# A change to a kernel

A Trainium2 kernel in raw Bass. Each change is traced through the code before it is run; then its result is given, and at the end why.

## The inputs

The reference program's inputs, by name, type and shape:

~~~text
x: int32 [16, 256]
itok_BS_0_15: int32 [16, 256]
itok_BS_0_3: int32 [16, 256]
itok_BS_0_9999: int32 [16, 256]
itok_BS_0_2047: int32 [16, 256]
fside_BS_age_tau: float32 [16, 256]
fside_BS_delays_tau: float32 [16, 256]
L0_tok_word_table: float32 [8000, 192]
L0_tok_modalities_table: float32 [16, 192]
L0_tok_seg_table: float32 [4, 192]
L0_tok_npi_table: float32 [2500, 192]
L0_tok_posi_table: float32 [512, 192]
L0_tok_age_w: float32 [1, 191]
L0_tok_age_b: float32 [191]
L0_tok_age_w0: float32 [1, 1]
L0_tok_age_b0: float32 [1]
L0_tok_delay_w: float32 [1, 191]
L0_tok_delay_b: float32 [191]
L0_tok_delay_w0: float32 [1, 1]
L0_tok_delay_b0: float32 [1]
L0_tok_ln_gamma: float32 [192]
L0_tok_ln_beta: float32 [192]
L0_attn_qkv_w: float32 [576, 192]
L0_attn_qkv_b: float32 [576]
L0_attn_out_w: float32 [192, 192]
L0_attn_out_b: float32 [192]
L0_attn_rel_pos_emb: float32 [33, 16]
L0_ffn_fc1_w: float32 [768, 192]
L0_ffn_fc1_b: float32 [768]
L0_ffn_fc2_w: float32 [192, 768]
L0_ffn_fc2_b: float32 [192]
L0_ffn_gate_pair: float32 [6, 2, 192]
L0_ffn_atom_in_w: float32 [5, 768, 192]
L0_ffn_atom_in_b: float32 [5, 768]
L0_ffn_atom_out_w: float32 [5, 192, 768]
L0_ffn_atom_out_b: float32 [5, 192]
L0_ffn_balance_bias: float32 [6, 2]
~~~

## The kernel

This version passes the check below. Parts that the changes do not touch are left out, as marked.

~~~python
import concourse.bass as bass
from concourse import mybir
from contextlib import ExitStack
F32 = mybir.dt.float32
F32R = mybir.dt.float32r
I32 = mybir.dt.int32
ALU = mybir.AluOpType
ACT = mybir.ActivationFunctionType
AX = mybir.AxisListType
B, T, D = 16, 256, 192
P = 128
TC = T // P
TILES = B * TC
NH, HD = 12, 16
HG = 4
GRP = NH // HG
ROW = P // HG
REL = 16
NREL = 2 * REL + 1
BLK = 16
NEAR = 3 * BLK
EXT = NEAR + BLK - 1
BPT = P // BLK
KEYS = T + P + 2 * BLK
REL_AT = [BLK + P, BLK]
SHARED = 2 * 2 * NH * T
NEAR_AT = P
HID = 768
HT = HID // P
NTAB = 5
TABLE_ROWS = [8000, 16, 4, 2500, 512]
NCLS, NATOM = 6, 5
SCALE = -HD ** -0.5
EPS_EMB, EPS_LN, EPS_NORM = 1e-12, 1e-5, 1e-12
TURN = 6.283185307179586
TURN_HI = 6.28125
TURN_LO = TURN - TURN_HI
ROUND = 12582912.0
HALF_TURN = 3.1415925
BIG = 3.0e38
STACK = 3 * ROW
MASK = -(1 << 12)
DVE_COPIES = 3
LAST = D - P
class Chain:
    def __init__(self, eng, sem):
        self.eng, self.sem, self.n, self.past = eng, sem, 0, 0
    def __call__(self, instruction):
        instruction.then_inc(self.sem, 1)
        self.n += 1
        self.eng.wait_ge(self.sem, self.past + self.n)
    def loop(self, i, steps):
        self.n0, self.steps, self.past = self.n, steps, i * steps
    def done(self, iterations):
        assert self.n - self.n0 == self.steps, (self.n - self.n0, self.steps)
        self.n, self.past = self.n0 + iterations * self.steps, 0
def wait(eng, sem, value):
    if not isinstance(value, int) or value > 0:
        eng.wait_ge(sem, value)
def wait_alone(eng, sem, value, passed):
    if not isinstance(value, int):
        eng.wait_ge(sem, value)
        eng.sem_inc(passed, 1)
    elif value > 0:
        eng.wait_ge(sem, value)
def tower(nc, io):
    with ExitStack() as ctx:
        def sb(name, shape, dt=F32):
            return ctx.enter_context(nc.sbuf_tensor(name, shape, dt))
        def sem(name):
            return ctx.enter_context(nc.semaphore(name))
        h = sb("h", [P, TILES, D])
        bn6 = sb("bn6", [P, TILES, 6])
        mean = sb("mean", [P, TILES])
        rstd = sb("rstd", [P, TILES])
        st = sb("st", [P, 4, TILES])
        ident = sb("ident", [P, P])
        xn = sb("xn", [P, TC, D])
        xT = sb("xT", [P, 2, T])
        ids = sb("ids", [P, NTAB, TILES], I32)
        idf = sb("idf", [P, 2, NTAB, TILES])
        idx = sb("idx", [P, NTAB, TILES], I32)
        idx_now = sb("idx_now", [P, 2, NTAB, TC], I32)
        tau = sb("tau", [P, 2, TILES])
        with ExitStack() as before:
            shared = before.enter_context(nc.sbuf_tensor("shared", [P, SHARED], F32))
        operands = ctx.enter_context(
            nc.sbuf_tensor("operands", [P, SHARED], F32R))
        n_emb = 2 * TC * (NTAB + 2) * D
        emb = shared[:, 0:n_emb].rearrange("p (r c j d) -> p r c j d", r=2, c=TC, j=NTAB + 2)
        angle = shared[:, n_emb:n_emb + 2 * TC * D].rearrange("p (c w d) -> p c w d", c=TC, w=2)
        turns = shared[:, n_emb + 2 * TC * D:n_emb + 4 * TC * D]\
            .rearrange("p (c w d) -> p c w d", c=TC, w=2)
        at = n_emb + 4 * TC * D
        t2v_w, t2v_b = (shared[:, at + x * D:at + (x + 2) * D].rearrange("p (w d) -> p w d", w=2)
                        for x in (0, 2))
        gamma, beta = (shared[:, at + x * D:at + (x + 1) * D] for x in (4, 5))
        g_sel = sb("g_sel", [P, 2, NH, ROW])
        g_blk = sb("g_blk", [P, 2, NH])
        rel_hd = sb("rel_hd", [P, 2, NREL])
        span = sb("span", [P, 2])
        wq_n = sb("wq_n", [P, 2, D + 1])
        wq = sb("wq", [P, 2, NH * ROW])
# ... lines 104 to 139 left out
        NB = NCLS * B
        clsT = sb("clsT", [P, 2, NCLS, B])
        hcls = sb("hcls", [NB, D])
        bout = sb("bout", [P, 2, 2, NCLS])
        gate = sb("gate", [P, 2, NCLS, 2])
        bal = sb("bal", [P, 2, NCLS])
        ones = sb("ones", [P, P])
        taken = [0]
        def late_part(*shape):
            n = 1
            for x in shape:
                n *= x
            part = shared[:, taken[0]:taken[0] + n]
            taken[0] += n
            names = "abcd"[:len(shape)]
            return part.rearrange(f"p ({' '.join(names)}) -> p {' '.join(names)}",
                                  **dict(zip(names, shape)))
# ... lines 157 to 166 left out
        first = late_part(NCLS, B)
        cand = late_part(2, 2, NCLS, B)
        ycT = sb("ycT", [P, 2, NB])
        psum = ctx.enter_context(nc.psum_tensor("psum", [P, 8, 512], F32))
        scratch = nc.dram_tensor("rel_terms", [GRP, TC, P, EXT * HG], F32).ap()
        s = {n: sem(n) for n in (
            "ids_in", "time_in", "norm_in", "attn_in", "ffn_in", "gate_in", "wout_in", "win_in",
            "dve_chain", "pool_chain", "dve_passed", "pool_passed", "sp_passed", "idx_ok", "idx_staged", "emb_free", "angles",
            "sines", "h_ready", "deviation", "zeroed",
            "g_ready", "wq_psum", "wq_ready", "wk_ready", "relbd_ready", "ind_ready", "q_parts", "pT_act", "pT_dve", "inverse",
            "xn_ready", "xT_psum", "xT_ready", "qk_psum", "qk_ready", "r_psum",
            "r_ready", "v_psum", "v_ready", "v1_ready", "s_psum", "s_min", "p_ready", "pT_psum",
            "o_psum", "o_ready", "oT_ready", "out_psum", "h2_ready",
            "f_psum", "f_ready", "y_psum", "y_ready", "stored", "cls_in",
            "sq_ready", "norms_psum", "root", "root_ready", "gates", "exps", "weights",
            "hid_psum", "hid_ready", "cand_psum", "cand_ready", "yc_psum", "yc_ready")}
        gathered = [sem("gathered_even"), sem("gathered_odd")]
        r_stored = [sem(f"r_stored{g}") for g in range(GRP)]
        rel_in = [sem(f"rel_in{g}") for g in range(GRP)]
        N_RD = 16 * BPT
        q_in = [sem(f"q_in{k}") for k in range(HG)]
        k_in = [sem(f"k_in{k}") for k in range(HG)]
        N_ATTN = 12
        R_SLOTS = (5, 6, 10)
        QK = {7: 0, 9: 1, 11: 2, 1: 3, 2: 4, 3: 5}
        QK_OF = [("q", 0), ("k", 0), ("k", 1), ("k", 2), ("q", 1), ("q", 2)]
        block = ctx.enter_context(nc.Block())
        S0, T0, OB, XB, QB, RB = 0, 2, 4, 5, 6, 7
        def phase_b(eng, slot, before_loop=None):
            def body(b, r, now, before, ahead, ahead2):
                for k in range(NH):
                    slot(b, r, k, now, before, ahead, ahead2)
            body(-2, 0, False, False, False, True)
            body(-1, 1, False, False, True, True)
            body(0, 0, True, False, True, True)
            with eng.Fori(0, B // 2 - 2) as i:
                if before_loop:
                    before_loop(i)
                for r in range(2):
                    body(2 * i + r + 1, 1 - r, True, True, True, True)
            if before_loop:
                before_loop(None)
            body(B - 3, 1, True, True, True, True)
            body(B - 2, 0, True, True, True, False)
            body(B - 1, 1, True, True, False, False)
            body(B, 0, False, True, False, False)
        def copied(eng, b, k):
            if k < 0:
                b, k = b - 1, k + NH
            n, m = k // DVE_COPIES, k % DVE_COPIES
            if m == DVE_COPIES - 1:
                wait(eng, s["pT_dve"], b * (NH // DVE_COPIES) + n + 1)
            else:
                wait(eng, s["pT_act"], b * (NH - NH // DVE_COPIES) + n * (DVE_COPIES - 1) + m + 1)
        def phase_c(prepare, main, eng):
            prepare(0)
            for b in range(2):
                main(b, b)
                prepare(b + 1)
            with eng.Fori(1, B // 2 - 1) as i:
                for r in range(2):
                    main(2 * i + r, r)
                    prepare(2 * i + r + 1)
            main(B - 2, 0)
            prepare(B - 1)
            main(B - 1, 1)
        @block.sync
        def _(sp):
            def load(dst, name, sm):
                sp.dma_start(dst, io[name]).then_inc(s[sm], 16)
            load(ids[:, :, :], "ids", "ids_in")
            load(tau[:, :, :], "tau", "time_in")
            load(t2v_w[:, :, :], "t2v_w", "time_in")
            load(t2v_b[:, :, :], "t2v_b", "time_in")
            load(gamma[:, :], "gamma", "norm_in")
            load(beta[:, :], "beta", "norm_in")
            for dst, name in ((ident[:, :], "ident"), (g_sel[:, :, :, :], "g_sel"),
                              (g_blk[:, :, :], "g_blk"), (rel_hd[:, :, :], "rel_hd"),
                              (wq_n[:, :, :], "wq_n"), (wk_d[:, :, :], "wk"), (wv[:, :, :], "wv"),
                              (wo[:, :, :], "wo"), (rel32[:, :], "rel32"), (hmask[:, :], "hmask"),
                              (q_mask[:, :], "q_mask"), (k_ind[:, :], "k_ind"),
                              ):
                load(dst, name, "attn_in")
            load(b2[:, :], "b2", "ffn_in")
            for dst, name in ((bout[:, :, :, :], "bout"), (gate[:, :, :, :], "gate"),
                              (bal[:, :, :], "bal"), (ones[:, :], "ones")):
                load(dst, name, "gate_in")
            def store_terms(b, g):
                wait_alone(sp, s["r_ready"], b * GRP + g + 1, s["sp_passed"])
                wait_alone(sp, rel_in[g], b * N_RD, s["sp_passed"])
                sp.dma_start(scratch[g].rearrange("c p e -> p c e"), r_sb[:, g, :, :])\
                    .then_inc(r_stored[g], 16)
            def windows(b, g):
                wait_alone(sp, r_stored[g], (b + 1) * 16, s["sp_passed"])
                wait_alone(sp, s["s_min"], (b - 1) * NH + HG * (g + 1), s["sp_passed"])
                for a in range(BPT):
                    rows = bass.AP(
                        tensor=scratch.tensor,
                        offset=(g * TC * P + a * BLK) * EXT * HG + (BLK - 1) * HG,
                        ap=[[(EXT - 1) * HG, BLK], [P * EXT * HG, TC], [1, NEAR * HG]])
                    at = NEAR_AT + a * BLK
                    sp.dma_start(rel[a * BLK:(a + 1) * BLK, g, :, at:at + NEAR, :], rows)\
                        .then_inc(rel_in[g], 16)
# ... lines 270 to 289 left out
            with sp.Fori(0, B) as b:
                wait_alone(sp, s["y_ready"], b + 1, s["sp_passed"])
                sp.dma_start(out[bass.ds(b, 1), :, :, :].rearrange("b p c d -> p (b c) d"),
                             h[:, bass.ds(b * TC, TC), :]).then_inc(s["stored"], 16)
            sp.wait_ge(s["stored"], 16 * B)
            sp.wait_ge(s["yc_ready"], 1)
# ... lines 296 to 300 left out
        def _(pool):
            chain = Chain(pool, s["pool_chain"])
            chain(pool.memset(near[:, :], 0.0))
            pool.sem_inc(s["zeroed"], 1)
            chain(pool.memset(v1[:, :, :, :], 1.0))
            chain(pool.memset(wk[:, :, :, :], 0.0))
            chain(pool.memset(xT[LAST:P, 1, :], 0.0))
            chain(pool.memset(clsT[LAST:P, 1, :, :], 0.0))
            chain(pool.memset(xT[LAST:LAST + 1, 1, :], 1.0))
            chain(pool.memset(clsT[LAST:LAST + 1, 1, :, :], 1.0))
            pool.sem_inc(s["zeroed"], 1)
            tables = [io["word"], io["modal"], io["seg"], io["npi"], io["posi"]]
            pool.wait_ge(s["idx_ok"], 1)
            with pool.Fori(0, B // 2) as i:
                for r in range(2):
                    b = 2 * i + r
                    wait_alone(pool, s["emb_free"], b + 1, s["pool_passed"])
                    pool.tensor_copy(idx_now[:, r, :, :], idx[:, :, bass.ds(b * TC, TC)])\
                        .then_inc(s["idx_staged"], 1)
                    wait_alone(pool, s["idx_staged"], b + 1, s["pool_passed"])
                    for c in range(TC):
                        for j in range(NTAB):
                            pool.indirect_dma_start(
                                out=emb[:, r, c, j, :], out_offset=None, in_=tables[j],
                                in_offset=bass.IndirectOffsetOnAxis(
                                    ap=idx_now[:, r, j, c:c + 1], axis=0))\
                                .then_inc(gathered[r], 16)
            def stack(b, r, side, parts, rows):
                wait_alone(pool, s["s_psum"], (b - 1) * NH, s["pool_passed"])
                for k in range(HG):
                    for n, part in enumerate(parts):
                        pool.dma_start(side[n * ROW:n * ROW + rows, r, :, k, :],
                                       part[k * ROW:k * ROW + rows, :, :].bitcast(F32R))\
                            .then_inc(k_in[k] if side is sK else q_in[k], 16)
            def stack_parts(b, r):
                wait_alone(pool, s["qk_ready"], b * len(QK) + QK_OF.index(("k", GRP - 1)) + 1,
                           s["pool_passed"])
                stack(b, r, sK, (k_hi, k_lo, k_hi), HD)
                wait_alone(pool, s["q_parts"], b + 1, s["pool_passed"])
                stack(b, r, sQ, (q_hi, q_hi, q_lo), ROW)
            def values(b):
                pool.wait_ge(s["v_ready"], b + 1)
                wait_alone(pool, s["o_psum"], b * GRP, s["pool_passed"])
                pool.tensor_copy(v1[:, :, :, 0:HD],
                                 v_new[:, :, :].rearrange("p c (h d) -> p c h d", d=HD))\
                    .then_inc(s["v1_ready"], 1)
            pool.wait_ge(s["ind_ready"], 1)
            for b in range(2):
                stack_parts(b, b)
                values(b)
            with pool.Fori(1, B // 2) as i:
                for r in range(2):
                    stack_parts(2 * i + r, r)
                    values(2 * i + r)
        @block.scalar
        def _(act):
            act.preload_act_table(ACT.Sin)
            with act.Fori(0, B // 2) as i:
                for r in range(2):
                    b = 2 * i + r
                    act.wait_ge(s["angles"], b + 1)
                    act.activation(emb[:, r, :, NTAB:NTAB + 2, D - 1:D], angle[:, :, :, D - 1:D],
                                   ACT.Copy)
                    act.activation(emb[:, r, :, NTAB:NTAB + 2, 0:D - 1],
                                   angle[:, :, :, 0:D - 1], ACT.Sin).then_inc(s["sines"], 1)
            def root(k):
                act.wait_ge(s["root"], k)
                act.activation(st[:, 1, :], st[:, 0, :], ACT.Sqrt).then_inc(s["root_ready"], 1)
            root(1)
            root(2)
            act.preload_act_table(ACT.Exp)
            act.wait_ge(s["attn_in"], 16 * N_ATTN)
            act.wait_ge(s["h_ready"], B)
            for r in range(2):
# ... lines 375 to 377 left out
            last.then_inc(s["ind_ready"], 1)
            def slot(b, r, k, now, before, ahead, ahead2):
                n = k + 2
                if now if n < NH else ahead:
                    unit, g, hg = b * NH + n, (n % NH) // HG, n % HG
                    act.wait_ge(s["s_min"], unit + 1)
                    wait(act, s["pT_psum"], unit - 1)
                    for c in range(TC):
                        ins = act.activation(prob[:, n % 2, c, :], ssum[:, n % 2, c, :], ACT.Exp,
# ... lines 387 to 389 left out
                if now and k % DVE_COPIES < DVE_COPIES - 1:
                    act.wait_ge(s["pT_psum"], b * NH + k + 1)
                    wait(act, s["o_psum"], (b - 1) * GRP + k // HG + 1)
                    act.activation(pT[:, k // HG, k % HG, :, :]
                                   .rearrange("p s t -> p (s t)"), psum[:, T0 + k % 2, :],
                                   ACT.Copy).then_inc(s["pT_act"], 1)
                if ahead2 and k == 6:
                    u = b + 2
# ... lines 398 to 418 left out
            def outputs(b, g):
                act.wait_ge(s["o_psum"], b * GRP + g + 1)
                wait(act, s["oT_ready"], b * GRP + g)
                act.activation(o_sb[:, :], psum[:, OB, 0:T], ACT.Copy).then_inc(s["o_ready"], 1)
# ... lines 423 to 425 left out
            def transposed(b):
                act.wait_ge(s["xT_psum"], B + b + 1)
                act.activation(xT[:, 0, :], psum[:, 6, 0:T], ACT.Copy)
                act.activation(xT[0:LAST, 1, :], psum[0:LAST, 6, T:2 * T], ACT.Copy)\
                    .then_inc(s["xT_ready"], 1)
            def gelus(b, r):
                for j in range(3):
                    act.wait_ge(s["f_psum"], b * 3 + j + 1)
                    if j == 0:
                        wait(act, s["y_psum"], b - 1)
                    act.activation(gT[:, r, 2 * j:2 * j + 2, :].rearrange("p n t -> p (n t)"),
                                   psum[:, 3 * r + j, :], ACT.Gelu).then_inc(s["f_ready"], 1)
# ... lines 438 to 451 left out
        def _(dve):
            chain = Chain(dve, s["dve_chain"])
            dve.wait_ge(s["ids_in"], 16)
            chain(dve.tensor_copy(idf[:, 0, :, :], ids[:, :, :]))
            for j, rows in enumerate(TABLE_ROWS):
                last = dve.tensor_scalar(idf[:, 1, j, :], idf[:, 0, j, :], 0.0, float(rows),
                                         ALU.is_lt, ALU.mult)
            chain(last)
            chain(dve.tensor_tensor(idf[:, 0, :, :], idf[:, 0, :, :], idf[:, 1, :, :], ALU.add))
            for j, rows in enumerate(TABLE_ROWS):
                last = dve.tensor_scalar(idf[:, 1, j, :], idf[:, 0, j, :], 0.0, float(rows - 1),
                                         ALU.max, ALU.min)
            chain(last)
            dve.tensor_copy(idx[:, :, :], idf[:, 1, :, :]).then_inc(s["idx_ok"], 1)
            dve.sem_inc(s["emb_free"], 2)
            dve.wait_ge(s["time_in"], 48)
            body = chain
            with dve.Fori(0, B // 2) as i:
                chain.loop(i, 2 * 6)
                for r in range(2):
                    b = 2 * i + r
                    if r:
                        dve.wait_ge(s["sines"], b)
                    for c in range(TC):
                        for w in range(2):
                            last = dve.scalar_tensor_tensor(
                                angle[:, c, w, :], t2v_w[:, w, :],
                                tau[:, w, bass.ds(b * TC + c, 1)], t2v_b[:, w, :],
                                ALU.mult, ALU.add)
# ... lines 481 to 484 left out
                    chain(dve.tensor_scalar(n, a, 1.0 / TURN, ROUND, ALU.mult, ALU.add))
                    chain(dve.tensor_scalar(n, n, ROUND, None, ALU.subtract))
                    chain(dve.scalar_tensor_tensor(a, n, -TURN_HI, a, ALU.mult, ALU.add))
                    chain(dve.scalar_tensor_tensor(a, n, -TURN_LO, a, ALU.mult, ALU.add))
                    dve.tensor_scalar(a, a, HALF_TURN, -HALF_TURN, ALU.min, ALU.max)\
                        .then_inc(s["angles"], 1)
                    dve.wait_ge(s["sines"], b + 1)
                    dve.wait_ge(gathered[r], (i + 1) * 16 * TC * NTAB)
                    rows = h[:, bass.ds(b * TC, TC), :]
                    chain(dve.tensor_reduce(rows, emb[:, r, :, :, :]
                                            .rearrange("p c j d -> p c d j"), AX.X, ALU.add))
                    for c in range(TC):
                        last = dve.bn_stats(bn6[:, bass.ds(b * TC + c, 1), :],
                                            h[:, bass.ds(b * TC + c, 1), :])
                    last.then_inc(s["emb_free"], 1)
            chain.done(B // 2)
            dve.wait_ge(s["emb_free"], B + 2)
            def deviations(eps, k):
                m0, m1 = bn6[:, :, 1], bn6[:, :, 4]
                v0, v1_ = bn6[:, :, 2], bn6[:, :, 5]
                dve.tensor_tensor(st[:, 2, :], m0, m1, ALU.subtract)
                dve.tensor_tensor(st[:, 3, :], v0, v1_, ALU.add)
                chain(dve.tensor_tensor(mean[:, :], m0, m1, ALU.add))
                chain(dve.tensor_tensor(st[:, 2, :], st[:, 2, :], st[:, 2, :], ALU.mult))
                chain(dve.tensor_scalar(st[:, 3, :], st[:, 3, :], 1.0 / D, eps,
                                        ALU.mult, ALU.add))
                dve.tensor_scalar(mean[:, :], mean[:, :], 0.5, None, ALU.mult)
                chain(dve.scalar_tensor_tensor(st[:, 0, :], st[:, 2, :], 0.25, st[:, 3, :],
                                               ALU.mult, ALU.add))
                dve.sem_inc(s["root"], 1)
                dve.wait_ge(s["root_ready"], k)
                chain(dve.reciprocal(st[:, 2, :], st[:, 1, :]))
                chain(dve.tensor_tensor(st[:, 3, :], st[:, 2, :], st[:, 2, :], ALU.mult))
                chain(dve.tensor_tensor(st[:, 3, :], st[:, 3, :], st[:, 0, :], ALU.mult))
                chain(dve.tensor_scalar(st[:, 3, :], st[:, 3, :], -0.5, 1.5, ALU.mult, ALU.add))
                chain(dve.tensor_tensor(rstd[:, :], st[:, 3, :], st[:, 2, :], ALU.mult))
            def normalise(dst, b):
                for c in range(TC):
                    tile = bass.ds(b * TC + c, 1)
                    last = dve.tensor_scalar(dst[c], h[:, tile, :], mean[:, tile],
                                             rstd[:, tile], ALU.subtract, ALU.mult)
                return last
            deviations(EPS_EMB, 1)
            dve.wait_ge(s["norm_in"], 32)
            with dve.Fori(0, B) as b:
                chain.loop(b, 3)
                rows = h[:, bass.ds(b * TC, TC), :]
                chain(normalise([h[:, bass.ds(b * TC + c, 1), :] for c in range(TC)], b))
                chain(dve.tensor_tensor(rows, rows, gamma[:, None, :].to_broadcast([P, TC, D]),
                                        ALU.mult))
                chain(dve.tensor_tensor(rows, rows, beta[:, None, :].to_broadcast([P, TC, D]),
                                        ALU.add))
                for c in range(TC):
                    last = dve.bn_stats(bn6[:, bass.ds(b * TC + c, 1), :],
                                        h[:, bass.ds(b * TC + c, 1), :])
                last.then_inc(s["h_ready"], 1)
            chain.done(B)
            dve.wait_ge(s["h_ready"], B)
            deviations(EPS_LN, 2)
            dve.wait_ge(s["attn_in"], 16 * N_ATTN)
            chain(dve.tensor_tensor(span[:, :], rel_hd[:, :, NREL - 1], rel_hd[:, :, 0],
                                    ALU.subtract))
# ... lines 547 to 569 left out
            def xn_rows(b):
                wait(dve, s["xT_psum"], b)
                normalise([xn[:, c, :] for c in range(TC)], b).then_inc(s["xn_ready"], 1)
            def slot(b, r, k, now, before, ahead, ahead2):
                n = k + 2
                if now if n < NH else ahead:
# ... lines 576 to 613 left out
                if k in QK and (ahead2 if QK[k] < 3 else ahead):
# ... lines 615 to 629 left out
                    if n == len(QK) - 1:
# ... lines 631 to 636 left out
                        dve.tensor_tensor(q_lo[:, :, :], qT[:, :, :], q_hi[:, :, :],
                                          ALU.subtract).then_inc(s["q_parts"], 1)
                if ahead2 and k == 4:
                    xn_rows(b + 2)
            def outputs(b, g):
                dve.wait_ge(s["o_ready"], b * GRP + g + 1)
                wait(dve, s["out_psum"], TC * b)
                dve.tensor_tensor(oT[:, g, :], o_sb[:, :], psum[:, OB, T:2 * T], ALU.mult)\
                    .then_inc(s["oT_ready"], 1)
            def loops(i):
                if i is None:
                    chain.done(B // 2 - 2)
                else:
                    chain.loop(i, 2 * (1 + 2 * GRP + 1))
            phase_b(dve, slot, loops)
            dve.wait_ge(s["h2_ready"], B)
            deviations(EPS_LN, 3)
            dve.wait_ge(s["ffn_in"], 48)
            def prepare(b):
                wait(dve, s["xT_psum"], B + b)
                normalise([xn[:, c, :] for c in range(TC)], b).then_inc(s["xn_ready"], 1)
                dve.wait_ge(s["xT_ready"], B + b + 1)
                dve.tensor_copy(clsT[:, 0, :, bass.ds(b, 1)], xT[:, 0, 0:NCLS, None])
                dve.tensor_copy(clsT[0:LAST, 1, :, bass.ds(b, 1)], xT[0:LAST, 1, 0:NCLS, None])\
                    .then_inc(s["sq_ready"], 1)
            def results(b, r):
                rows = h[:, bass.ds(b * TC, TC), :]
                dve.wait_ge(s["cls_in"], 16 * NCLS)
                dve.wait_ge(s["y_psum"], b + 1)
                chain(dve.tensor_tensor(rows, psum[:, 7, 0:TC * D]
                                        .rearrange("p (c d) -> p c d", c=TC), rows, ALU.add))
                dve.tensor_tensor(rows, rows, b2[:, None, :].to_broadcast([P, TC, D]), ALU.add)\
                    .then_inc(s["y_ready"], 1)
# ... lines 670 to 673 left out
                    prepare(2 * i + r + 1)
                    results(2 * i + r, r)
            chain.done(B // 2 - 1)
            prepare(B - 1)
            results(B - 2, 0)
            results(B - 1, 1)
            dve.wait_ge(s["gate_in"], 64)
            dve.wait_ge(s["sq_ready"], B)
            for t, n in ((0, P), (1, LAST)):
                c = clsT[0:n, t, :, :].rearrange("p n b -> p (n b)")
                g = gate[0:n, t, :, :].rearrange("p n r -> p (n r)")
                dve.tensor_tensor(sq[0:n, t, 0:NB], c, c, ALU.mult)
                dve.tensor_tensor(sq[0:n, t, NB:], g, g, ALU.mult)
# ... lines 687 to 747 left out
            dve.wait_ge(s["yc_psum"], 1)
            dve.tensor_tensor(hcls[:, :], psum[0:NB, 6, 0:D], hcls[:, :], ALU.add)\
                .then_inc(s["yc_ready"], 1)
        @block.tensor
        def _(pe):
            mm = nc.tensor.matmul
            pe.wait_ge(s["attn_in"], 16 * N_ATTN)
            pe.wait_ge(s["g_ready"], 1)
            for bank, lo, hi in ((S0, 0, P), (T0, P, D + 1)):
                for t in range(2):
                    last = mm(psum[0:hi - lo, bank, 0:NH * ROW], wq_n[:, t, lo:hi],
                              g_sel[:, t, :, :].rearrange("p h r -> p (h r)"),
                              start=t == 0, stop=t == 1)
# ... lines 761 to 764 left out
            pe.wait_ge(s["zeroed"], 2)
            def slot(b, r, k, now, before, ahead, ahead2):
                n = k + 2
                if now if n < NH else ahead:
                    unit, g, hg = b * NH + n, (n % NH) // HG, n % HG
                    u, ru = (b, r) if n < NH else (b + 1, 1 - r)
                    if g == 0:
                        pe.wait_ge(q_in[hg], (u + 1) * 3 * 16)
                        pe.wait_ge(k_in[hg], (u + 1) * 3 * 16)
                    wait(pe, s["s_min"], unit - 1)
                    for c in range(TC):
                        last = mm(psum[:, S0 + n % 2, c * T:(c + 1) * T],
# ... lines 777 to 790 left out
                if ahead2 and k == 6:
                    u = b + 2
                    pe.wait_ge(s["xn_ready"], u + 1)
                    wait(pe, s["v_ready"], u)
                    for c in range(TC):
                        nc.tensor.transpose(psum[:, XB, c * P:(c + 1) * P], xn[:, c, 0:P],
# ... lines 797 to 882 left out
            def second(b, r):
                pe.wait_ge(s["f_ready"], b * 3 + 3)
                wait(pe, s["y_ready"], b)
                for c in range(TC):
                    for n in range(HT):
                        last = mm(psum[:, 7, c * D:(c + 1) * D], gT[:, r, n, c * P:(c + 1) * P],
                                  w2[:, n, :], start=n == 0, stop=n == HT - 1)
                last.then_inc(s["y_psum"], 1)
# ... lines 891 to 902 left out
            second(B - 1, 1)
            pe.wait_ge(s["win_in"], 16)
            pe.wait_ge(s["wout_in"], 16)
            pe.wait_ge(s["sq_ready"], B)
            pe.wait_ge(s["f_ready"], 3 * B)
            def of_atom(columns, route, a):
                c = columns[:, route, :, :]
                if a < 3:
                    return c[:, 2 * a:2 * a + 2, :]
                return c.rearrange("p (k q) b -> p k q b", q=2)[:, :, a - 3, :]
# ... lines 913 to 937 left out
                                  start=n == 0, stop=n == HT - 1)
            last.then_inc(s["cand_psum"], 1)
            pe.wait_ge(s["cand_ready"], 1)
            nc.tensor.transpose(psum[0:NB, 6, 0:P], ycT[:, 0, :], ident[:, :])
            nc.tensor.transpose(psum[0:NB, 6, P:D], ycT[0:LAST, 1, :], ident[0:LAST, 0:LAST])\
                .then_inc(s["yc_psum"], 1)
INPUTS = ["x", "itok_BS_0_15", "itok_BS_0_3", "itok_BS_0_9999", "itok_BS_0_2047"]
def kernel(**inputs):
    import numpy as np
    import concourse.bacc as bacc
    from concourse.bass_utils import run_bass_kernel_spmd as run
    a = {k: np.asarray(v) for k, v in inputs.items()}
    t = {k[len("L0_tok_"):]: v for k, v in a.items() if k.startswith("L0_tok_")}
    at = {k[len("L0_attn_"):]: v for k, v in a.items() if k.startswith("L0_attn_")}
    f = {k[len("L0_ffn_"):]: v for k, v in a.items() if k.startswith("L0_ffn_")}
    def by_tile(v):
        return v.reshape(-1, P).T
    def rows(v):
        return np.broadcast_to(v, (P,) + v.shape)
    def halves(*parts):
        v = np.concatenate(parts, 0)
        full = np.zeros((2 * P,) + v.shape[1:], v.dtype)
        full[:v.shape[0]] = v
        return full.reshape((2, P) + v.shape[1:]).swapaxes(0, 1)
    def spread(v):
        full = np.zeros((GRP, HG, ROW) + v.shape[1:], v.dtype)
        full[:, :, :HD] = v.reshape((GRP, HG, HD) + v.shape[1:])
        return full.reshape((GRP, P) + v.shape[1:]).swapaxes(0, 1)
    part, tok = np.arange(P), np.arange(T)
    qkv_w, qkv_b = at["qkv_w"], at["qkv_b"]
    wo = spread(at["out_w"].T).copy()
    wo[HD, 0] = at["out_b"]
    rel_T = at["rel_pos_emb"].T
    place = (part % ROW - HD)[:, None]
    high = (part // ROW != 1)[:, None]
# ... lines 973 to 977 left out
    g_sel = np.zeros((2 * P, NH, ROW), np.float32)
    g_sel[:, :, :HD] = same[:, :, None] * (hd[:, None, None] % HD == np.arange(HD))
    left, right = [0, 0, 1, 1, 2, 2], [3, 4, 3, 4, 3, 4]
    arrays = {
        "ids": np.stack([by_tile(a[n]) for n in INPUTS], 1),
        "tau": np.stack([by_tile(a["fside_BS_age_tau"]), by_tile(a["fside_BS_delays_tau"])], 1),
        "t2v_w": rows(np.stack([np.concatenate([t["age_w"][0], t["age_w0"][0]]),
                                np.concatenate([t["delay_w"][0], t["delay_w0"][0]])])),
        "t2v_b": rows(np.stack([np.concatenate([t["age_b"], t["age_b0"]]),
                                np.concatenate([t["delay_b"], t["delay_b0"]])])),
        "gamma": rows(t["ln_gamma"]), "beta": rows(t["ln_beta"]),
        "word": t["word_table"], "modal": t["modalities_table"], "seg": t["seg_table"],
        "npi": t["npi_table"], "posi": t["posi_table"],
        "ident": np.eye(P, dtype=np.float32),
        "g_sel": halves(g_sel), "g_blk": halves(same.astype(np.float32)),
        "rel_hd": halves(np.tile(rel_T, (NH, 1))),
        "wq_n": halves(np.concatenate([qkv_w[0:D], qkv_b[0:D, None]], 1)),
        "wk": halves(qkv_w[D:2 * D].T, qkv_b[None, D:2 * D]),
        "wv": halves(qkv_w[2 * D:].T, qkv_b[None, 2 * D:]),
        "wo": wo,
        "rel32": spread(np.tile(rel_T, (NH, 1)))[:, 0],
# ... lines 999 to 1010 left out
    io = {k: nc.dram_tensor(f"in_{k}", v.shape, mybir.dt.from_np(v.dtype),
                            kind="ExternalInput").ap() for k, v in arrays.items()}
    io["out"] = nc.dram_tensor("out_y", (B, T, D), F32, kind="ExternalOutput").ap()
# ... lines 1014 to 1017 left out
~~~

## The check

Each version is built for the chip and then run in the instruction-level simulator with its race detector on. The run must end, and the outputs must be finite and agree with the reference within bounds. A version can fail by a data race, a semaphore race, a deadlock, NaN or inf, wrong values, a read of memory that it has not written, or a refusal by the build. The simulator fills memory that was never written with NaN and refuses most reads of bytes that still belong to an earlier tile. The race detector takes semaphore waits and drains, with what follows from them, as order. Queue order serves between TensorE's matmuls and transposes, except in the row-tile case below; on another engine it does not order a compute instruction's write after an earlier compute instruction's read, whatever the distance. It also counts as data races, when nothing orders them, two engines on one PSUM bank and 32-partition quadrant, reads included; two matmuls from different row tiles of one tiling mode into one bank and quadrant; and two Pool instructions in which different Q7 cores both read or both write the same 16 partitions, the cores being counted from each operand's start partition. A wait on an engine's compute instruction covers its earlier compute instructions. Most reads of SBUF or PSUM bytes last written under another tensor's name are refused, padding included.

## Change 1, to the kernel above

~~~diff
--- before.py
+++ after.py
@@ -27,8 +27,9 @@
 NEAR_AT = P
 HID = 768
 HT = HID // P
-NTAB = 5
-TABLE_ROWS = [8000, 16, 4, 2500, 512]
+TABLE_ROWS = [8000, 2500, 512, 16, 4]
+NTAB = len(TABLE_ROWS)
+NGATHER = 3
 NCLS, NATOM = 6, 5
 SCALE = -HD ** -0.5
 EPS_EMB, EPS_LN, EPS_NORM = 1e-12, 1e-5, 1e-12
@@ -75,26 +76,34 @@
         rstd = sb("rstd", [P, TILES])
         st = sb("st", [P, 4, TILES])
         ident = sb("ident", [P, P])
+        ones = sb("ones", [P, P])
         xn = sb("xn", [P, TC, D])
         xT = sb("xT", [P, 2, T])
         ids = sb("ids", [P, NTAB, TILES], I32)
         idf = sb("idf", [P, 2, NTAB, TILES])
-        idx = sb("idx", [P, NTAB, TILES], I32)
-        idx_now = sb("idx_now", [P, 2, NTAB, TC], I32)
+        idx = sb("idx", [P, NGATHER, TILES], I32)
+        idx_now = sb("idx_now", [P, 2, NGATHER, TC], I32)
+        pair = sb("pair", [P, TILES])
+        row_no = sb("row_no", [P, 1])
         tau = sb("tau", [P, 2, TILES])
         with ExitStack() as before:
             shared = before.enter_context(nc.sbuf_tensor("shared", [P, SHARED], F32))
         operands = ctx.enter_context(
             nc.sbuf_tensor("operands", [P, SHARED], F32R))
-        n_emb = 2 * TC * (NTAB + 2) * D
-        emb = shared[:, 0:n_emb].rearrange("p (r c j d) -> p r c j d", r=2, c=TC, j=NTAB + 2)
+        n_emb = 2 * TC * (NGATHER + 2) * D
+        emb = shared[:, 0:n_emb].rearrange("p (r c j d) -> p r c j d", r=2, c=TC,
+                                               j=NGATHER + 2)
         angle = shared[:, n_emb:n_emb + 2 * TC * D].rearrange("p (c w d) -> p c w d", c=TC, w=2)
         turns = shared[:, n_emb + 2 * TC * D:n_emb + 4 * TC * D]\
             .rearrange("p (c w d) -> p c w d", c=TC, w=2)
         at = n_emb + 4 * TC * D
         t2v_w, t2v_b = (shared[:, at + x * D:at + (x + 2) * D].rearrange("p (w d) -> p w d", w=2)
                         for x in (0, 2))
-        gamma, beta = (shared[:, at + x * D:at + (x + 1) * D] for x in (4, 5))
+        gamma, beta, pairs, modal, seg = (shared[:, at + x * D:at + (x + 1) * D]
+                                          for x in (4, 5, 6, 7, 8))
+        at += 9 * D
+        diag, one_hot = (shared[:, at + x:at + x + 2 * T].rearrange("p (r t) -> p r t", r=2)
+                         for x in (0, 2 * T))
         g_sel = sb("g_sel", [P, 2, NH, ROW])
         g_blk = sb("g_blk", [P, 2, NH])
         rel_hd = sb("rel_hd", [P, 2, NREL])
@@ -143,7 +152,6 @@
         bout = sb("bout", [P, 2, 2, NCLS])
         gate = sb("gate", [P, 2, NCLS, 2])
         bal = sb("bal", [P, 2, NCLS])
-        ones = sb("ones", [P, P])
         taken = [0]
         def late_part(*shape):
             n = 1
@@ -170,7 +178,7 @@
         psum = ctx.enter_context(nc.psum_tensor("psum", [P, 8, 512], F32))
         scratch = nc.dram_tensor("rel_terms", [GRP, TC, P, EXT * HG], F32).ap()
         s = {n: sem(n) for n in (
-            "ids_in", "time_in", "norm_in", "attn_in", "ffn_in", "gate_in", "wout_in", "win_in",
+            "ids_in", "small_in", "stats", "pairs_ready", "diag_ready", "id_psum", "one_hot_ready", "sum_psum", "summed", "time_in", "norm_in", "attn_in", "ffn_in", "gate_in", "wout_in", "win_in",
             "dve_chain", "pool_chain", "dve_passed", "pool_passed", "sp_passed", "idx_ok", "idx_staged", "emb_free", "angles",
             "sines", "h_ready", "deviation", "zeroed",
             "g_ready", "wq_psum", "wq_ready", "wk_ready", "relbd_ready", "ind_ready", "q_parts", "pT_act", "pT_dve", "inverse",
@@ -186,12 +194,26 @@
         N_RD = 16 * BPT
         q_in = [sem(f"q_in{k}") for k in range(HG)]
         k_in = [sem(f"k_in{k}") for k in range(HG)]
-        N_ATTN = 12
+        N_ATTN = 11
         R_SLOTS = (5, 6, 10)
         QK = {7: 0, 9: 1, 11: 2, 1: 3, 2: 4, 3: 5}
         QK_OF = [("q", 0), ("k", 0), ("k", 1), ("k", 2), ("q", 1), ("q", 2)]
         block = ctx.enter_context(nc.Block())
         S0, T0, OB, XB, QB, RB = 0, 2, 4, 5, 6, 7
+        ID0, SUM0 = 0, 2
+        def phase_a(step):
+            def unrolled(eng, before_loop=None):
+                step(0, 0, True, False)
+                step(1, 1, True, True)
+                with eng.Fori(1, B // 2) as i:
+                    if before_loop:
+                        before_loop(i - 1)
+                    for r in range(2):
+                        step(2 * i + r, r, True, True)
+                if before_loop:
+                    before_loop(None)
+                step(B, 0, False, True)
+            return unrolled
         def phase_b(eng, slot, before_loop=None):
             def body(b, r, now, before, ahead, ahead2):
                 for k in range(NH):
@@ -235,12 +257,15 @@
             def load(dst, name, sm):
                 sp.dma_start(dst, io[name]).then_inc(s[sm], 16)
             load(ids[:, :, :], "ids", "ids_in")
+            for dst, name in ((ident[:, :], "ident"), (ones[:, :], "ones"),
+                              (row_no[:, :], "row_no"), (modal, "modal"), (seg, "seg")):
+                load(dst, name, "small_in")
             load(tau[:, :, :], "tau", "time_in")
             load(t2v_w[:, :, :], "t2v_w", "time_in")
             load(t2v_b[:, :, :], "t2v_b", "time_in")
             load(gamma[:, :], "gamma", "norm_in")
             load(beta[:, :], "beta", "norm_in")
-            for dst, name in ((ident[:, :], "ident"), (g_sel[:, :, :, :], "g_sel"),
+            for dst, name in ((g_sel[:, :, :, :], "g_sel"),
                               (g_blk[:, :, :], "g_blk"), (rel_hd[:, :, :], "rel_hd"),
                               (wq_n[:, :, :], "wq_n"), (wk_d[:, :, :], "wk"), (wv[:, :, :], "wv"),
                               (wo[:, :, :], "wo"), (rel32[:, :], "rel32"), (hmask[:, :], "hmask"),
@@ -249,7 +274,7 @@
                 load(dst, name, "attn_in")
             load(b2[:, :], "b2", "ffn_in")
             for dst, name in ((bout[:, :, :, :], "bout"), (gate[:, :, :, :], "gate"),
-                              (bal[:, :, :], "bal"), (ones[:, :], "ones")):
+                              (bal[:, :, :], "bal")):
                 load(dst, name, "gate_in")
             def store_terms(b, g):
                 wait_alone(sp, s["r_ready"], b * GRP + g + 1, s["sp_passed"])
@@ -309,7 +334,7 @@
             chain(pool.memset(xT[LAST:LAST + 1, 1, :], 1.0))
             chain(pool.memset(clsT[LAST:LAST + 1, 1, :, :], 1.0))
             pool.sem_inc(s["zeroed"], 1)
-            tables = [io["word"], io["modal"], io["seg"], io["npi"], io["posi"]]
+            tables = [io["word"], io["npi"], io["posi"]]
             pool.wait_ge(s["idx_ok"], 1)
             with pool.Fori(0, B // 2) as i:
                 for r in range(2):
@@ -319,7 +344,7 @@
                         .then_inc(s["idx_staged"], 1)
                     wait_alone(pool, s["idx_staged"], b + 1, s["pool_passed"])
                     for c in range(TC):
-                        for j in range(NTAB):
+                        for j in range(NGATHER):
                             pool.indirect_dma_start(
                                 out=emb[:, r, c, j, :], out_offset=None, in_=tables[j],
                                 in_offset=bass.IndirectOffsetOnAxis(
@@ -355,14 +380,21 @@
         @block.scalar
         def _(act):
             act.preload_act_table(ACT.Sin)
-            with act.Fori(0, B // 2) as i:
-                for r in range(2):
-                    b = 2 * i + r
+            def step(b, r, now, before):
+                if now:
                     act.wait_ge(s["angles"], b + 1)
-                    act.activation(emb[:, r, :, NTAB:NTAB + 2, D - 1:D], angle[:, :, :, D - 1:D],
+                    wait(act, s["sum_psum"], b - 1)
+                    act.activation(emb[:, r, :, NGATHER:, D - 1:D], angle[:, :, :, D - 1:D],
                                    ACT.Copy)
-                    act.activation(emb[:, r, :, NTAB:NTAB + 2, 0:D - 1],
+                    act.activation(emb[:, r, :, NGATHER:, 0:D - 1],
                                    angle[:, :, :, 0:D - 1], ACT.Sin).then_inc(s["sines"], 1)
+                if before:
+                    act.wait_ge(s["sum_psum"], b)
+                    act.activation(h[:, bass.ds((b - 1) * TC, TC), :],
+                                   psum[:, SUM0 + 1 - r, 0:TC * D]
+                                   .rearrange("p (c d) -> p c d", c=TC), ACT.Copy)\
+                        .then_inc(s["summed"], 1)
+            phase_a(step)(act)
             def root(k):
                 act.wait_ge(s["root"], k)
                 act.activation(st[:, 1, :], st[:, 0, :], ACT.Sqrt).then_inc(s["root_ready"], 1)
@@ -462,16 +494,21 @@
                 last = dve.tensor_scalar(idf[:, 1, j, :], idf[:, 0, j, :], 0.0, float(rows - 1),
                                          ALU.max, ALU.min)
             chain(last)
-            dve.tensor_copy(idx[:, :, :], idf[:, 1, :, :]).then_inc(s["idx_ok"], 1)
-            dve.sem_inc(s["emb_free"], 2)
+            dve.tensor_copy(idx[:, :, :], idf[:, 1, 0:NGATHER, :]).then_inc(s["idx_ok"], 1)
+            chain(dve.scalar_tensor_tensor(pair[:, :], idf[:, 1, NGATHER, :],
+                                           float(TABLE_ROWS[NGATHER + 1]),
+                                           idf[:, 1, NGATHER + 1, :], ALU.mult, ALU.add))
+            dve.wait_ge(s["small_in"], 16 * 5)
+            dve.tensor_tensor(pairs, modal, seg, ALU.add).then_inc(s["pairs_ready"], 1)
             dve.wait_ge(s["time_in"], 48)
-            body = chain
-            with dve.Fori(0, B // 2) as i:
-                chain.loop(i, 2 * 6)
-                for r in range(2):
-                    b = 2 * i + r
-                    if r:
-                        dve.wait_ge(s["sines"], b)
+            def step(b, r, now, before):
+                if now:
+                    wait(dve, s["id_psum"], b - 1)
+                    for c in range(TC):
+                        last = dve.tensor_scalar(diag[:, r, c * P:(c + 1) * P], ident[:, :],
+                                                 pair[:, bass.ds(b * TC + c, 1)], None, ALU.mult)
+                    last.then_inc(s["diag_ready"], 1)
+                    wait(dve, s["sines"], b)
                     for c in range(TC):
                         for w in range(2):
                             last = dve.scalar_tensor_tensor(
@@ -488,17 +525,23 @@
                     chain(dve.scalar_tensor_tensor(a, n, -TURN_LO, a, ALU.mult, ALU.add))
                     dve.tensor_scalar(a, a, HALF_TURN, -HALF_TURN, ALU.min, ALU.max)\
                         .then_inc(s["angles"], 1)
-                    dve.wait_ge(s["sines"], b + 1)
-                    dve.wait_ge(gathered[r], (i + 1) * 16 * TC * NTAB)
-                    rows = h[:, bass.ds(b * TC, TC), :]
-                    chain(dve.tensor_reduce(rows, emb[:, r, :, :, :]
-                                            .rearrange("p c j d -> p c d j"), AX.X, ALU.add))
-                    for c in range(TC):
-                        last = dve.bn_stats(bn6[:, bass.ds(b * TC + c, 1), :],
-                                            h[:, bass.ds(b * TC + c, 1), :])
-                    last.then_inc(s["emb_free"], 1)
-            chain.done(B // 2)
-            dve.wait_ge(s["emb_free"], B + 2)
+                    dve.wait_ge(s["id_psum"], b + 1)
+                    wait(dve, s["sum_psum"], b - 1)
+                    dve.tensor_scalar(one_hot[:, r, :], psum[:, ID0 + r, 0:T], row_no[:, 0:1],
+                                      None, ALU.is_equal).then_inc(s["one_hot_ready"], 1)
+                if before:
+                    dve.wait_ge(s["summed"], b)
+                    for c in range(TC):
+                        last = dve.bn_stats(bn6[:, bass.ds((b - 1) * TC + c, 1), :],
+                                            h[:, bass.ds((b - 1) * TC + c, 1), :])
+                    last.then_inc(s["stats"], 1)
+            def loops(i):
+                if i is None:
+                    chain.done(B // 2 - 1)
+                else:
+                    chain.loop(i, 2 * 5)
+            phase_a(step)(dve, loops)
+            dve.wait_ge(s["stats"], B)
             def deviations(eps, k):
                 m0, m1 = bn6[:, :, 1], bn6[:, :, 4]
                 v0, v1_ = bn6[:, :, 2], bn6[:, :, 5]
@@ -527,13 +570,16 @@
             deviations(EPS_EMB, 1)
             dve.wait_ge(s["norm_in"], 32)
             with dve.Fori(0, B) as b:
-                chain.loop(b, 3)
-                rows = h[:, bass.ds(b * TC, TC), :]
-                chain(normalise([h[:, bass.ds(b * TC + c, 1), :] for c in range(TC)], b))
-                chain(dve.tensor_tensor(rows, rows, gamma[:, None, :].to_broadcast([P, TC, D]),
-                                        ALU.mult))
-                chain(dve.tensor_tensor(rows, rows, beta[:, None, :].to_broadcast([P, TC, D]),
-                                        ALU.add))
+                chain.loop(b, 2)
+                tiles = [bass.ds(b * TC + c, 1) for c in range(TC)]
+                for x in tiles:
+                    last = dve.scalar_tensor_tensor(h[:, x, :], h[:, x, :], mean[:, x],
+                                                    gamma[:, None, :], ALU.subtract, ALU.mult)
+                chain(last)
+                for x in tiles:
+                    last = dve.scalar_tensor_tensor(h[:, x, :], h[:, x, :], rstd[:, x],
+                                                    beta[:, None, :], ALU.mult, ALU.add)
+                chain(last)
                 for c in range(TC):
                     last = dve.bn_stats(bn6[:, bass.ds(b * TC + c, 1), :],
                                         h[:, bass.ds(b * TC + c, 1), :])
@@ -677,7 +723,7 @@
             prepare(B - 1)
             results(B - 2, 0)
             results(B - 1, 1)
-            dve.wait_ge(s["gate_in"], 64)
+            dve.wait_ge(s["gate_in"], 48)
             dve.wait_ge(s["sq_ready"], B)
             for t, n in ((0, P), (1, LAST)):
                 c = clsT[0:n, t, :, :].rearrange("p n b -> p (n b)")
@@ -751,6 +797,31 @@
         @block.tensor
         def _(pe):
             mm = nc.tensor.matmul
+            pe.wait_ge(s["small_in"], 16 * 5)
+            pe.wait_ge(s["pairs_ready"], 1)
+            def step(b, r, now, before):
+                if now:
+                    pe.wait_ge(s["diag_ready"], b + 1)
+                    wait(pe, s["one_hot_ready"], b - 1)
+                    mm(psum[:, ID0 + r, 0:T], ones[:, :], diag[:, r, :], start=True, stop=True)\
+                        .then_inc(s["id_psum"], 1)
+                if before:
+                    pe.wait_ge(s["one_hot_ready"], b)
+                    pe.wait_ge(s["sines"], b)
+                    wait(pe, s["summed"], b - 2)
+                    pe.wait_ge(gathered[1 - r], ((b - 1) // 2 + 1) * 16 * TC * NGATHER
+                               if isinstance(b, int) else (b - r) * 8 * TC * NGATHER
+                               if r == 0 else (b + 1) * 8 * TC * NGATHER)
+                    for c in range(TC):
+                        out = psum[:, SUM0 + 1 - r, c * D:(c + 1) * D]
+                        mm(out, one_hot[:, 1 - r, c * P:(c + 1) * P], pairs, start=True,
+                           stop=False)
+                        for j in range(NGATHER + 2):
+                            last = mm(out, ident[:, :], emb[:, 1 - r, c, j, :], start=False,
+                                      stop=j == NGATHER + 1)
+                    last.then_inc(s["sum_psum"], 1)
+                    pe.sem_inc(s["emb_free"], 1)
+            phase_a(step)(pe)
             pe.wait_ge(s["attn_in"], 16 * N_ATTN)
             pe.wait_ge(s["g_ready"], 1)
             for bank, lo, hi in ((S0, 0, P), (T0, P, D + 1)):
@@ -941,7 +1012,7 @@
             nc.tensor.transpose(psum[0:NB, 6, 0:P], ycT[:, 0, :], ident[:, :])
             nc.tensor.transpose(psum[0:NB, 6, P:D], ycT[0:LAST, 1, :], ident[0:LAST, 0:LAST])\
                 .then_inc(s["yc_psum"], 1)
-INPUTS = ["x", "itok_BS_0_15", "itok_BS_0_3", "itok_BS_0_9999", "itok_BS_0_2047"]
+INPUTS = ["x", "itok_BS_0_9999", "itok_BS_0_2047", "itok_BS_0_15", "itok_BS_0_3"]
 def kernel(**inputs):
     import numpy as np
     import concourse.bacc as bacc
@@ -963,6 +1034,8 @@
         full = np.zeros((GRP, HG, ROW) + v.shape[1:], v.dtype)
         full[:, :, :HD] = v.reshape((GRP, HG, HD) + v.shape[1:])
         return full.reshape((GRP, P) + v.shape[1:]).swapaxes(0, 1)
+    def up(v):
+        return np.concatenate([v, np.zeros((P - v.shape[0],) + v.shape[1:], v.dtype)], 0)
     part, tok = np.arange(P), np.arange(T)
     qkv_w, qkv_b = at["qkv_w"], at["qkv_b"]
     wo = spread(at["out_w"].T).copy()
@@ -986,7 +1059,10 @@
         "t2v_b": rows(np.stack([np.concatenate([t["age_b"], t["age_b0"]]),
                                 np.concatenate([t["delay_b"], t["delay_b0"]])])),
         "gamma": rows(t["ln_gamma"]), "beta": rows(t["ln_beta"]),
-        "word": t["word_table"], "modal": t["modalities_table"], "seg": t["seg_table"],
+        "word": t["word_table"],
+        "modal": up(np.repeat(t["modalities_table"], TABLE_ROWS[4], 0)),
+        "seg": up(np.tile(t["seg_table"], (TABLE_ROWS[3], 1))),
+        "row_no": part[:, None].astype(np.float32),
         "npi": t["npi_table"], "posi": t["posi_table"],
         "ident": np.eye(P, dtype=np.float32),
         "g_sel": halves(g_sel), "g_blk": halves(same.astype(np.float32)),
~~~

### Trace

1. The hunks, in order.
 - Constants: tables reordered to [8000, 2500, 512, 16, 4], `NTAB = len(TABLE_ROWS)`, `NGATHER = 3`.
 - Buffers: `ones` moved up. `idx` and `idx_now` shrink to three tables. New `pair` and `row_no`. `emb` has 5 slots instead of 7. `pairs`, `modal`, `seg`, `diag`, `one_hot` are carved from `shared`.
 - Eight new semaphores. `N_ATTN` goes 12 to 11. `ID0 = 0`, `SUM0 = 2`, and a `phase_a` helper.
 - Loads: five on `small_in`. `ident` leaves `attn_in`, `ones` leaves `gate_in`.
 - Pool: three tables, loop over `NGATHER`.
 - Scalar: `step` with the sines, then a copy of PSUM banks 2/3 into `h`.
 - Vector: `idx` copy, `pair`, `pairs`, diagonals, one-hots, statistics. The reduction goes, and so do the `emb_free` lines. The normalisation is rewritten and the `gate_in` wait is 48.
 - Tensor: a new `step` with banks 0 to 3, ending in an `emb_free` increment.
 - Host: new input order, expanded `modal` and `seg`, `row_no`.

2. Space in `shared`. SHARED is 2·2·12·256 = 12288 floats. `n_emb` = 2·2·5·192 = 3840; angle and turns bring it to 5376; nine rows of 192 bring it to 7104; `diag` and `one_hot` add 512 each, giving 8128. It fits. The tuple unpacking runs the generators before `at += 9 * D`, so the views start from 5376. Outside `shared`, `idx` loses 256 bytes, `idx_now` 32, and `pair` adds 128, `row_no` a few. No growth.

3. Load counts. `small_in` has five DMAs, and both waits ask 16·5, the full total. `gate_in` has `bout`, `gate`, `bal`: 48, as waited. `attn_in` has g_sel, g_blk, rel_hd, wq_n, wk, wv, wo, rel32, hmask, q_mask, k_ind = 11, matching `N_ATTN`. All three agree.

4. Pair arithmetic. `pair` = modal id · TABLE_ROWS[4] + seg id = 4m + s. The host repeats `modal` rows 4 times and tiles `seg` 16 times, so row 4m + s of `pairs` is the right sum. `ones.T @ diag` puts token t's pair number in every row of column t, and `is_equal` with `row_no` gives a one-hot with rows as the contraction. `up` fills rows 64 to 127 with zeros, so no unwritten bytes enter the product. The order of INPUTS matches the table order. The values come out right.

5. New operands. `pairs`, `diag`, `one_hot`, `ident`, `ones` and `emb` are F32 SBUF tensors and the outputs are PSUM: 256 columns, or 2·192 = 384, within one 2 KiB bank. The one-hot takes one PSUM tensor input plus a [P,1] SBUF scalar, which the Trainium skill's PSUM page permits, since pointer scalars do not count against the limit of one PSUM tensor. In banks 2/3 the group for c = 0 is finished before c = 1 starts with its flag set, so clearing the bank's bits harms no open group. Legal as printed.

6. Vector chain count. Old: six steps a batch, one of them the reduction. In the printed new body there are four chained calls plus, by the old count of 6, one in the lines left out (481 to 484), so 5 a batch and `2 * 5` a trip. Trips run 1 to 7 and `before_loop(i - 1)` gives past 0 to 6; `done(7)` matches. Whether those hidden lines use the removed alias `body` cannot be seen, and nothing printed suggests it.

7. First batch on Vector and Tensor. b = 0: the diagonals need `ident` (`small_in` 80) and `pair` (chained). `diag_ready` becomes 1, Tensor writes bank 0, `id_psum` = 1, and Vector reads it into `one_hot`, giving `one_hot_ready` = 1. The sines need `angles` = 1, and Scalar posts `sines` = 1. b = 1: bank 1, `id_psum` = 2, `one_hot_ready` = 2. Every one of these waits has its increment.

8. Tensor step b = 1, `before` part. It waits `one_hot_ready` ≥ 1, `sines` ≥ 1, then `gathered[0]` ≥ (0 // 2 + 1)·16·2·3 = 96. Middle trip b = 6: `gathered[1]` ≥ 6·48 = 288, three odd batches (1, 3, 5) of 96; b = 7: `gathered[0]` ≥ 8·48 = 384, four even batches. Last: b = 16 wants `gathered[1]` ≥ 8·96 = 768. The arithmetic is sound, so the open question is who lets the gathers start.

9. Pool, batch 0. The unchanged lines read `wait_alone(pool, s["emb_free"], b + 1, s["pool_passed"])`, with b a register expression, so `wait_ge` is emitted with target 1 at b = 0. Before the change `dve.sem_inc(s["emb_free"], 2)` preceded the loop and let batches 0 and 1 through. The diff deletes that line, and the `idx` hunk puts only `pair` and `pairs` in its place.

10. Is there another source of the first credit? The old closing wait was `dve.wait_ge(s["emb_free"], B + 2)`: two initial plus one per batch, so the hidden original lines hold no necessary extra one. The Pool target stays `b + 1`, as the two neighbouring hunk headers keep the same offset of 25 lines. The only printed increment now is `pe.sem_inc(s["emb_free"], 1)`, at the end of Tensor's `before` part, after the wait of step 8. Thus Pool waits for `emb_free` 1, Tensor for `gathered[0]` 96, which only Pool's six gathers of batch 0 can post. The cycle is closed.

11. What else stops. At b = 1 Scalar waits `sum_psum` ≥ 1 and Vector waits `summed` ≥ 1, both downstream of Tensor. The output loop on the sync engine waits for `y_ready`. Nothing outside the cycle can move it.

12. A later place. `pe.sem_inc(s["emb_free"], 1)` follows the last matmul with no wait. The Trainium skill's PSUM page states that an increment on a trailing sequencer instruction may fire while the matmul is in flight, so a gather might overwrite `emb` under a read. Batch 2's gather would need `emb_free` ≥ 3, which by this count comes only after batch 2 itself is summed, so it is never reached.

13. Other races before the stop. Slot reuse of `angle` has `sines` ≥ b; Scalar's `emb` columns are guarded by `sum_psum` ≥ b − 1; `one_hot` by `sum_psum`, bank 0/1 by `one_hot_ready`. In batches 0 and 1 each producer and consumer pair printed is ordered by a semaphore carried on the producing instruction or on a later compute instruction of its engine. No earlier fault appears.

14. Weighing. The stall on `emb_free` holds on every schedule and arises at the first gather. The unfenced increment of step 12 is only possible and lies beyond the stall. Forecast: the run should never end, with Pool at `emb_free` ≥ 1 and Tensor at `gathered[0]` ≥ 96.

Verdict before the run: it deadlocks (chance of passing: 3 in 100).

### Result

The version deadlocked.

~~~text
DeadlockException: Deadlock detected!
simulate(): machine quiescent with 43 timeline(s) still parked — deadlock:
  core 0 I-1399: parked on SemWait { wait: SyncWait { sync_type: semaphore, id: 108, ant_name: Some("summed"), wait_mode: sem_ge_imm, wait_value: Some(1), wait_reg: None }, receive_overhead_ns: 7 }
  core 0 I-269: parked on SemWait { wait: SyncWait { sync_type: semaphore, id: 123, ant_name: Some("emb_free"), wait_mode: sem_ge_reg, wait_value: None, wait_reg: Some("Pool_tmp_266") }, receive_overhead_ns: 8 }
  core 0 I-3031: parked on SemWait { wait: SyncWait { sync_type: semaphore, id: 177, ant_name: Some("gathered_even"), wait_mode: sem_ge_imm, wait_value: Some(96), wait_reg: None }, receive_overhead_ns: 29 }
[cut]
~~~

## Trying a fix

Steps 9 and 10 found this. I-269 is Pool's register wait on `emb_free`, I-3031 Tensor's wait for `gathered_even` 96, I-1399 Vector's wait for `summed` 1. Vector must restore two credits, ordered before Tensor's increments. Step 12's increment also needs a completion wait.

~~~diff
--- before.py
+++ after.py
@@ -496,4 +496,5 @@
             chain(last)
             dve.tensor_copy(idx[:, :, :], idf[:, 1, 0:NGATHER, :]).then_inc(s["idx_ok"], 1)
+            dve.sem_inc(s["emb_free"], 2)
             chain(dve.scalar_tensor_tensor(pair[:, :], idf[:, 1, NGATHER, :],
                                            float(TABLE_ROWS[NGATHER + 1]),
@@ -821,4 +822,5 @@
                                       stop=j == NGATHER + 1)
                     last.then_inc(s["sum_psum"], 1)
+                    pe.wait_ge(s["sum_psum"], b)
                     pe.sem_inc(s["emb_free"], 1)
             phase_a(step)(pe)
~~~

Two credits pass batches 0 and 1; batch 2 needs 3, reached once batch 0 is summed. Waiting for `sum_psum` at `b` puts each Tensor credit after that batch's last matmul, so the slot is free. Tensor's first credit follows Vector's through the gather, so the counts are ordered. The remaining risk is a hidden fault in phases never reached, such as left-out users of `shared`. A pass is likely. Chance of passing: 84 in 100.

The patched version passed the check.

The run confirms that two restored credits, with Tensor's new wait, end the deadlock, and that no later phase fails in the simulator; the patched version was not run on a chip. It does not prove either hunk alone. The patch cures the fault and keeps the change. It gives up an overlap: Tensor drains each batch's sum before it issues its next matmul.

## Why change 1 failed

The rule comes from the code: a wait whose only increment lies behind that same wait never ends. Before the change, `dve.sem_inc(s["emb_free"], 2)` stood ahead of the loops and let both buffer slots start. A chip would hang too.

The second hunk rests on the Trainium skill's PSUM page: an increment on a trailing sequencer instruction, with no wait for the matmul and no drain before it, is not a completion signal. With the credits alone it could release batch 2's gather while Tensor still reads the slot (not run).

The trace in hindsight. The forecast was right, by the true cause. Steps 8 to 10 decided it: the 96 that Tensor asks for, the two deleted credits, and the one increment behind the wait.

Step 2's numbers hold. It says "`idx_now` 32": 2·5·2·4 = 80 bytes becomes 2·3·2·4 = 48, a loss of 32. The conclusion of no growth stands.

Step 6 is loose: `before_loop(i - 1)` passes a trip number from 0 to 6, while `past` is that number times the ten steps, 0 to 60. The chain count is still right.

Step 6 leaned on left-out lines for the fifth chained call; the patched version builds and passes with that count. The deadlock came before the increment of step 12 could do harm, and the patched version puts a wait in front of it, so no run tested that increment unguarded.

To carry over. When a change moves the release of a double buffer to another engine, look for the initial credits that were deleted with the old release, and check that the first wait can be met without an increment that lies behind it.
